# A change to a kernel

A Trainium2 kernel in Tile for eight cores. Each change is traced through the code before it is run; then its result is given, and at the end why.

## The kernel

This version passes the check below. Lines that stand in the diff are not repeated here, as marked.

~~~python
import numpy as np
import ml_dtypes
import concourse.bass as bass
import concourse.tile as tile
from concourse import mybir
F32 = mybir.dt.float32
BF = mybir.dt.bfloat16
I32 = mybir.dt.int32
ACT = mybir.ActivationFunctionType
ALU = mybir.AluOpType
AX = mybir.AxisListType
NEG = -1.0e30
EPS = 1e-5
SHIFT = 60.0
SH = ("core_a", "core_b", "hbm")
def input_shard_spec():
    return {
        "L0_ffn_experts_w1": (SH, None, None),
        "L0_ffn_experts_w2": (SH, None, None),
    }
def _tables():
    freqs = 10000.0 ** (-(np.arange(0, 256, 2, dtype=np.float32) / np.float32(256)))
    freqs = freqs[:8].astype(np.float32)
    tab = np.zeros((8, 128, 514), np.float32)
    msk = np.zeros((8, 128, 384), np.float32)
    p = np.arange(128)
    d = p % 32
    isk = d >= 16
    m = (d % 16) // 2
    r = p % 32
    sgn = np.where(d % 2 == 0, -1.0, 1.0)
    for c in range(8):
        t = (8 * np.arange(256) + c).astype(np.float32)
        ang = (t[None, :] * freqs[m][:, None]).astype(np.float32)
        tab[c, :, 0:256] = np.where(isk[:, None], np.cos(ang), 1.0)
        tab[c, :, 256:512] = np.where(isk[:, None], np.sin(ang) * sgn[:, None], 0.0)
        tab[c, :, 512] = isk
        tab[c, :, 513] = d == 0
        ck = np.repeat(np.arange(8), 32)
        ik = np.tile(np.arange(32), 8)
        msk[c, :, 0:256] = np.where(
            (8 * ik + ck)[None, :] > (8 * r + c)[:, None], NEG, 0.0)
        ck = np.repeat(np.arange(8), 16)
        ik = np.tile(np.arange(16), 8)
        msk[c, :, 256:384] = np.where(
            ((8 * ik + ck)[None, :] > (8 * r + c)[:, None]) & (r < 16)[:, None], NEG, 0.0)
    fix = np.zeros((128, 128 + 128 + 64), np.float32)
    fix[:, 0:128] = np.eye(128)
    fix[:, 128:256] = (r[:, None] == (np.arange(128) % 32)[None, :])
    fix[:, 256:320] = (r[:, None] == (np.arange(64) % 16)[None, :])
    return tab, msk.astype(ml_dtypes.bfloat16), fix.astype(ml_dtypes.bfloat16)
# ... lines 52 to 58 stand in the diff
    x_in = ins["L0_attn_x"]
    out = outs[0]
    tab_np, msk_np, fix_np = _tables()
    tab_d = nc.inline_tensor(tab_np.reshape(1024, 514), name="tabs")
    msk_d = nc.inline_tensor(msk_np.reshape(1024, 384), name="masks")
# ... lines 64 to 77 stand in the diff
        Y.dma_start(out=xt[:].unsqueeze(2), in_=xv[:, :, bass.ds(pid, 1), :])
        wk0 = cp.tile([128, 2, 64], BF, name="wk0")
        wv0 = cp.tile([128, 2, 64], BF, name="wv0")
        wq0 = cp.tile([128, 2, 256], BF, name="wq0")
        fix = cp.tile([128, 320], BF, name="fix")
        S.dma_start(out=fix[:], in_=fix_d[:, :])
# ... lines 84 to 92 stand in the diff
        w2r = cp.tile([128, 2, 8, 176], BF, name="w2r", tag="R2")
# ... lines 94 to 101 stand in the diff
        sdr = cp.tile([128, 2, 352], BF, name="sdr")
        gu = ins["L0_ffn_shared_gate_up"]
# ... lines 104 to 110 stand in the diff
        wq = cp.tile([128, 2, 4, 4, 32], BF, name="wq")
        V.memset(wq[:], 0.0)
        bkv = cp.tile([1, 4, 32], BF, name="bkv")
        bq = cp.tile([1, 4, 4, 32], BF, name="bq")
        V.memset(bq[:], 0.0)
        ones = cp.tile([1, 256], BF, name="ones")
        V.memset(ones[:], 1.0)
        cst = cp.tile([128, 4], F32, name="cst")
# ... lines 119 to 142 stand in the diff
            Y.dma_start(out=sur[:, 3 * half:3 * half + 2, :],
                        in_=gu[base:base + 256, :].rearrange("(k p) h -> p k h", p=128))
            Y.dma_start(out=sur[0:96, 3 * half + 2, :], in_=gu[base + 256:base + 352, :])
        Y.dma_start(out=sdr[:], in_=ins["L0_ffn_shared_down"].rearrange("(k p) i -> p k i", p=128))
        esel = cp.tile([64, 64, 16], BF, name="esel")
        G.tensor_copy(out=esel[:], in_=ident[0:64, 0:64].unsqueeze(2).broadcast_to([64, 64, 16]))
        def layernorm(srcs, dsts, tag):
            n = len(srcs)
            st = wp.tile([128, n, 6], F32, name="lnst", tag=f"lnst{tag}")
            mv = wp.tile([128, n, 2], F32, name="lnmv", tag=f"lnmv{tag}")
            rs = wp.tile([128, 2, n], F32, name="lnrs", tag=f"lnrs{tag}")
            for i in range(n):
                V.bn_stats(out=st[:, i], in_=srcs[i])
            for i in range(n):
                V.bn_aggr(out=mv[:, i], in_=st[:, i])
            V.tensor_scalar_add(out=rs[:, 0], in0=mv[:, :, 1], scalar1=EPS)
            G.tensor_tensor(out=rs[:, 1], in0=rs[:, 0], in1=cst[:, 2:2 + n], op=ALU.pow)
            for i in range(n):
                V.tensor_scalar(out=dsts[i], in0=srcs[i], scalar1=mv[:, i, 0:1], scalar2=rs[:, 1, i:i + 1],
                                op0=ALU.subtract, op1=ALU.mult)
        groups = [list(range(8))]
        kvm = cp.tile([128, 256], BF, name="kvm")
        kva = cp.tile([128, 8, 256], BF, name="kva")
        wpk = cp.tile([128, 11, 512], BF, name="wpk")
        wall = [cp.tile([128, 8, 512 * (e - s)], BF, name=f"wall{s}") for s, e in PIECES]
        ym = [cp.tile([128, 256], BF, name=f"ym{a}") for a in range(2)]
        ya = [cp.tile([128, 8, 256], BF, name=f"ya{a}") for a in range(2)]
        NP = len(PIECES)
        with tc.collective(replica_groups=groups,
                           shared_outs=[kva[:]] + [w[:] for w in wall] + [y[:] for y in ya],
                           sems=3 + NP) as cc:
# ... lines 174 to 186 stand in the diff
            T.matmul(pkv, lhsT=bkv[:].rearrange("p g d -> p (g d)"), rhs=ones[:], start=False, stop=True)
            t0 = wp.tile([128, 256], F32, name="t0", bufs=1)
            t1 = wp.tile([128, 256], F32, name="t1", bufs=1)
            V.stream_shuffle(out=t1[:], in_=pkv, mask=SWAP)
            V.tensor_tensor(out=t0[:], in0=pkv, in1=cosT, op=ALU.mult)
            V.tensor_tensor(out=t1[:], in0=t1[:], in1=sinT, op=ALU.mult)
            V.tensor_tensor(out=kvm[:], in0=t0[:], in1=t1[:], op=ALU.add)
            cc.remote_dma_broadcast_einops(kva[:], kvm[:], remote_sem=cc.sems[0],
                                           repeat="R p f -> S p R f")
            cc.wait_inc(cc.sems[0], 16, acquire=[kva[:]])
            q1 = cp.tile([128, 8, 4, 32], BF, name="q1")
# ... lines 198 to 204 stand in the diff
                    for k in range(2):
                        T.matmul(pq3[:, h, :], lhsT=wq[:, k, h].rearrange("p g d -> p (g d)"),
                                 rhs=xT[:, k, sl], start=(k == 0), stop=False)
                    T.matmul(pq3[:, h, :], lhsT=bq[:, h].rearrange("p g d -> p (g d)"),
                             rhs=ones[:, 0:128], start=False, stop=True)
                cosb = cosT[:, sl].unsqueeze(1).broadcast_to([128, 4, 128])
                sinb = sinT[:, sl].unsqueeze(1).broadcast_to([128, 4, 128])
                V.stream_shuffle(out=q0b[:].rearrange("p h t -> p (h t)"), in_=pq, mask=SWAP)
                V.tensor_tensor(out=q0a[:], in0=pq3, in1=cosb, op=ALU.mult)
                V.tensor_tensor(out=q0b[:], in0=q0b[:], in1=sinb, op=ALU.mult)
# ... lines 215 to 237 stand in the diff
            kau = cp.tile([128, 16, 8, 16], BF, name="kau", tag="R1")
            vau = cp.tile([128, 16, 4, 32], BF, name="vau", tag="R2")
            vre = cp.tile([128, 16, 8, 16], BF, name="vre")
            mpad = cp.tile([128, 8, 4, 32], BF, name="mpad")
            G.memset(mpad[:], 0.0)
            kv5 = kva[:].rearrange("p c (j i) -> p j c i", i=16)
            def p1_step(b, g):
                r = slice(32 * g, 32 * g + 32)
                if b == 0:
# ... lines 247 to 316 stand in the diff
            cbs = cp.tile([128, 8, 256], BF, name="cbs")
# ... lines 318 to 335 stand in the diff
                V.tensor_copy(out=lg[:], in_=pl)
                t8 = wp.tile([128, 8], F32, name="t8")
                V.max(out=t8[:], in_=lg[:])
                nm = wp.tile([128, 1], F32, name="nm")
                V.tensor_scalar_mul(out=nm[:], in0=t8[:, 0:1], scalar1=-1.0)
                ex = wp.tile([128, 64], F32, name="ex")
                S.activation(ex[:], lg[:], ACT.Exp, bias=nm[:])
                cu = wp.tile([128, 64], F32, name="cu")
                sm = wp.tile([128, 2], F32, name="sm")
                V.scalar_tensor_tensor(out=cu[:], in0=lg[:], scalar=t8[:, 5:6], in1=ex[:],
                                       op0=ALU.is_ge, op1=ALU.mult, accum_out=sm[:, 0:1])
# ... lines 347 to 375 stand in the diff
                        o = 352 * half + 128 * q
                        for k in range(2):
                            T.matmul(pg[half][0:n, 128 * q:128 * q + 128], lhsT=suT[:, k, o:o + n],
                                     rhs=xT2[:, k, sl], start=(k == 0), stop=(k == 1))
                for (p, c0, c1) in ((128, 0, 256), (96, 256, 384)):
                    sg = wp.tile([128, 384], F32, name="sg", bufs=1)
                    h3 = hs[:].rearrange("p q t -> p (q t)")
                    if a == 0:
                        S.activation(sg[0:p, c0:c1], pg[0][0:p, c0:c1], ACT.Tanh, scale=0.5)
                        V.scalar_tensor_tensor(out=sg[0:p, c0:c1], in0=sg[0:p, c0:c1], scalar=1.0,
                                               in1=pg[0][0:p, c0:c1], op0=ALU.add, op1=ALU.mult)
                        V.tensor_tensor(out=h3[0:p, c0:c1], in0=sg[0:p, c0:c1], in1=pg[1][0:p, c0:c1], op=ALU.mult)
                    else:
                        S.activation(sg[0:p, c0:c1], pg[0][0:p, c0:c1], ACT.Silu)
                        V.scalar_tensor_tensor(out=h3[0:p, c0:c1], in0=sg[0:p, c0:c1], scalar=2.0,
                                               in1=pg[1][0:p, c0:c1], op0=ALU.mult, op1=ALU.mult)
                def fin():
                    for q in range(3):
                        n = CH[q]
                        down(a, hs[0:n, q, :], sdT[0:n, q, :])
                return fin
            def ffn_up(a, u, g0, ng, ph):
                sl = slice(128 * a, 128 * a + 128)
                ph3 = ph.rearrange("p (g t) -> p g t", g=ng)
                for i in range(ng):
                    w = wsl(g0 + i, u)
# ... lines 402 to 411 stand in the diff
                else:
                    S.activation(hd[:, 0:ng], ph3, ACT.Silu)
                V.tensor_tensor(out=hc[:, 0:ng], in0=hd[:, 0:ng], in1=cbs[:, g0:g0 + ng, sl], op=ALU.mult)
                def fin(last=False):
                    for i in range(ng):
                        down(a, hc[:, i, :], wsl(g0 + i, u)[:, 256:512], last and i == ng - 1)
                return fin
            p1_order = [3, 2, 1, 0, 7, 6, 5, 4]
            for f in p1_steps(3):
                f()
            V.tensor_scalar(out=kau[:, 0:8], in0=kv5[:, 0:8], scalar1=tab[:, 512:513], scalar2=tab[:, 513:514],
                            op0=ALU.mult, op1=ALU.add)
# ... lines 424 to 430 stand in the diff
                              in_=pv_.rearrange("p j (g d) -> p j g d", g=4)[:, :, :, 0:16])
# ... lines 432 to 438 stand in the diff
                G.tensor_copy(out=vre[:, 8:16], in_=kv5[:, 8:16])
                vtrans(1)
# ... lines 441 to 515 stand in the diff
                cc.remote_dma_broadcast_einops(ya[a][:], ym[a][:], remote_sem=cc.sems[1 + NP + a],
                                               repeat="R p f -> S p R f")
# ... lines 518 to 533 stand in the diff
                f(True) if not pend else f()
            send(1)
~~~

## The check

Each version is built for the chip and then run in the instruction-level simulator with its race detector on. The run must end, and the outputs must be finite and agree with the reference within bounds. A version can fail by a data race, a semaphore race, a deadlock, NaN or inf, wrong values, a read of memory that it has not written, or a refusal by the build. The simulator fills memory that was never written with NaN and refuses most reads of bytes that still belong to an earlier tile. Tile gives a tile its slot at its first write; tiles of one tag take their slots in the order in which the code first writes them, while other ready work may be reordered; a deadlock over slots is found when the kernel is built.

## Change 1, to the kernel above

~~~diff
--- before.py
+++ after.py
@@ -52,7 +52,7 @@
 SWAP = [i ^ 1 for i in range(32)]
 SUMS = [16 + (i % 16) for i in range(32)]
 CH = [128, 128, 96]
-PIECES = [(0, 3), (3, 6), (6, 9), (9, 11)]
+PIECES = [(0, 2), (2, 4), (4, 8), (8, 11)]
 def kernel(tc, ins, outs):
     nc = tc.nc
     V, S, G, T, Y = nc.vector, nc.scalar, nc.gpsimd, nc.tensor, nc.sync
@@ -64,14 +64,17 @@
     fix_d = nc.inline_tensor(fix_np, name="fixed")
     with tc.sbuf_pool(name="const", bufs=1) as cp, \
             tc.sbuf_pool(name="work", bufs=2) as wp, \
-            tc.psum_pool(name="ps", bufs=1) as pp:
-        S4 = pp.tile([128, 4, 512], F32, name="S4")
-        PH = pp.tile([128, 2, 512], F32, name="PH")
-        AC = pp.tile([128, 512], F32, name="AC")
-        MB = pp.tile([128, 512], F32, name="MB")
-        S4b = S4[:].bitcast(BF)
-        PHb = PH[:].bitcast(BF)
-        MBb = MB[:].bitcast(BF)
+            tc.psum_pool(name="psS", bufs=2) as psS, \
+            tc.psum_pool(name="psP", bufs=2) as psP, \
+            tc.psum_pool(name="psY", bufs=1) as psY, \
+            tc.psum_pool(name="psV", bufs=1) as psV:
+        def big(dtype=F32, shape=(128, 2, 512)):
+            return psS.tile(list(shape), dtype, name="S", tag="S")
+        def ph_(dtype=F32, shape=(128, 512)):
+            return psP.tile(list(shape), dtype, name="P", tag="P")
+        def one(dtype=F32, shape=(128, 512)):
+            return psP.tile(list(shape), dtype, name="M", tag="P")
+        y0 = psY.tile([128, 256], F32, name="y0")
         pid = Y.partition_id()
         xt = cp.tile([128, 2, 256], BF, name="xt")
         xv = x_in[0].rearrange("(a p c) h -> p a c h", a=2, p=128, c=8)
@@ -84,9 +87,10 @@
         S.dma_start(out=wk0[:], in_=ins["L0_attn_Wk"].rearrange("(k p) n -> p k n", p=128))
         S.dma_start(out=wv0[:], in_=ins["L0_attn_Wv"].rearrange("(k p) n -> p k n", p=128))
         S.dma_start(out=wq0[:], in_=ins["L0_attn_Wq"].rearrange("(k p) n -> p k n", p=128))
-        S.preload_act_table_set("exp_and_others")
         tab = cp.tile([128, 514], F32, name="tab")
         Y.dma_start(out=tab[:], in_=tab_d[bass.ds(pid * 128, 128), :])
+        msk = cp.tile([128, 384], BF, name="msk")
+        Y.dma_start(out=msk[:], in_=msk_d[bass.ds(pid * 128, 128), :])
         w1r = cp.tile([128, 11, 256], BF, name="w1r", tag="R1")
         w1v = ins["L0_ffn_experts_w1"].rearrange("e i h -> (e i) h").rearrange("(p u) h -> p u h", u=11)
         Y.dma_start(out=w1r[:], in_=w1v)
@@ -94,8 +98,6 @@
         w2v = ins["L0_ffn_experts_w2"].rearrange("e (k p) i -> p k e i", p=128)
         for k in range(2):
             Y.dma_start(out=w2r[:, k], in_=w2v[:, k])
-        msk = cp.tile([128, 384], BF, name="msk")
-        Y.dma_start(out=msk[:], in_=msk_d[bass.ds(pid * 128, 128), :])
         wo = cp.tile([128, 4, 256], BF, name="wo")
         gwr = cp.tile([64, 256], BF, name="gwr")
         sur = cp.tile([128, 6, 256], BF, name="sur")
@@ -104,7 +106,7 @@
         ident = fix[:, 0:128]
         oh1 = fix[:, 128:256]
         oh2 = fix[:, 256:320]
-        V.memset(AC[:], 0.0)
+        V.memset(y0[:], 0.0)
         wrm = cp.tile([128, 512], BF, name="wrm")
         V.memset(wrm[:], 0.0)
         wkv = cp.tile([128, 2, 4, 32], BF, name="wkv")
@@ -119,24 +121,25 @@
         V.memset(cst[:, 0:1], 0.0)
         V.memset(cst[:, 1:2], -SHIFT)
         V.memset(cst[:, 2:4], -0.5)
-        G.dma_start(out=bkv[:, :, 16:32], in_=ins["L0_attn_bk"].rearrange("(g d) -> g d", g=4).unsqueeze(0))
-        G.dma_start(out=bkv[:, :, 0:16], in_=ins["L0_attn_bv"].rearrange("(g d) -> g d", g=4).unsqueeze(0))
-        for g in range(4):
-            G.dma_start(out=bq[:, :, g, 16:32],
-                        in_=ins["L0_attn_bq"][64 * g:64 * g + 64].rearrange("(h d) -> h d", h=4).unsqueeze(0))
+        S.dma_start(out=bkv[:, :, 16:32], in_=ins["L0_attn_bk"].rearrange("(g d) -> g d", g=4).unsqueeze(0))
+        S.dma_start(out=bkv[:, :, 0:16], in_=ins["L0_attn_bv"].rearrange("(g d) -> g d", g=4).unsqueeze(0))
+        S.dma_start(out=bq[0, :, :, 16:32],
+                    in_=ins["L0_attn_bq"].rearrange("(g h d) -> h g d", g=4, h=4))
+        S.preload_act_table_set("exp_and_others")
         G.memset(wo[:], 0.0)
         V.tensor_copy(out=wkv[:, :, :, 0:16], in_=wv0[:].rearrange("p k (g d) -> p k g d", g=4))
         V.tensor_copy(out=wkv[:, :, :, 16:32], in_=wk0[:].rearrange("p k (g d) -> p k g d", g=4))
         for k in range(2):
             V.tensor_copy(out=wq[:, k, :, :, 16:32], in_=wq0[:, k, :].rearrange("p (g h d) -> p h g d", g=4, h=4))
         def warm(n):
+            mw = big()[:, 0]
             for i in range(n):
-                T.matmul(MB[:], lhsT=wrm[:, 0:128], rhs=wrm[:], start=True, stop=True)
+                T.matmul(mw, lhsT=wrm[:, 0:128], rhs=wrm[:], start=True, stop=True)
         warm(14)
         for g in range(4):
-            G.dma_start(out=wo[32 * g:32 * g + 16, :, :],
+            Y.dma_start(out=wo[32 * g:32 * g + 16, :, :],
                         in_=ins["L0_attn_Wo"][64 * g:64 * g + 64, :].rearrange("(h d) n -> d h n", d=16))
-        G.dma_start(out=wo[16:32, 0, :], in_=ins["L0_attn_bo"][:].unsqueeze(0).broadcast_to([16, 256]))
+        Y.dma_start(out=wo[16:32, 0, :], in_=ins["L0_attn_bo"][:].unsqueeze(0).broadcast_to([16, 256]))
         Y.dma_start(out=gwr[:], in_=ins["L0_ffn_gate_w"][:, :])
         for half in range(2):
             base = 352 * half
@@ -174,13 +177,13 @@
             xn = cp.tile([128, 2, 256], BF, name="xn")
             xT = cp.tile([128, 2, 256], BF, name="xT")
             layernorm([xt[:, 0, :], xt[:, 1, :]], [xn[:, 0, :], xn[:, 1, :]], "0")
-            pt = PHb[:, 0, 0:512].rearrange("p (k a t) -> p k a t", k=2, a=2)
+            pt = one(BF, (128, 2, 2, 128))
             for a in range(2):
                 for k in range(2):
                     T.transpose(pt[:, k, a, :], xn[:, a, 128 * k:128 * k + 128], ident)
-            V.tensor_copy(out=xT[:], in_=PHb[:, 0, 0:512].rearrange("p (k t) -> p k t", k=2))
+            V.tensor_copy(out=xT[:], in_=pt[:].rearrange("p k a t -> p k (a t)"))
             cosT, sinT = tab[:, 0:256], tab[:, 256:512]
-            pkv = PH[:, 1, 0:256]
+            pkv = one(F32, (128, 256))[:]
             for k in range(2):
                 T.matmul(pkv, lhsT=wkv[:, k].rearrange("p g d -> p (g d)"), rhs=xT[:, k, :],
                          start=(k == 0), stop=False)
@@ -198,7 +201,8 @@
             q2 = cp.tile([128, 8, 4, 32], BF, name="q2")
             q0a = wp.tile([128, 4, 128], F32, name="q0a", bufs=1)
             q0b = wp.tile([128, 4, 128], F32, name="q0b", bufs=1)
-            def qproj(a, pq):
+            def qproj(a):
+                pq = ph_()[:]
                 sl = slice(128 * a, 128 * a + 128)
                 pq3 = pq.rearrange("p (h t) -> p h t", h=4)
                 for h in range(4):
@@ -215,23 +219,21 @@
                 V.tensor_tensor(out=q1[:, 4 * a:4 * a + 4].rearrange("p b h i -> p h b i"),
                                 in0=q0a[:].rearrange("p h (b i) -> p h b i", b=4),
                                 in1=q0b[:].rearrange("p h (b i) -> p h b i", b=4), op=ALU.add)
-            qproj(0, PH[:, 0, :])
-            def wtrans(u, half):
-                slot = (2 * u + half) % 16
-                o = S4b[:, slot // 4, 256 * (slot % 4):256 * (slot % 4) + 256]
-                for k in range(2):
-                    if half == 0:
-                        T.transpose(o[:, 128 * k:128 * k + 128], w1r[:, u, 128 * k:128 * k + 128], ident)
-                    else:
-                        T.transpose(o[:, 128 * k:128 * k + 128],
+            qproj(0)
+            def wtrans(u0):
+                n = min(2, 11 - u0)
+                o = ph_(BF, (128, 2, 512))
+                for i in range(n):
+                    u = u0 + i
+                    for k in range(2):
+                        T.transpose(o[:, i, 128 * k:128 * k + 128], w1r[:, u, 128 * k:128 * k + 128], ident)
+                    for k in range(2):
+                        T.transpose(o[:, i, 256 + 128 * k:384 + 128 * k],
                                     w2r[:, k].rearrange("p e (r u) -> p (e r) u", u=11)[:, :, u], ident)
-                if half == 1:
-                    s2 = (2 * u) % 16
-                    S.copy(wpk[:, u, :], S4b[:, s2 // 4, 256 * (s2 % 4):256 * (s2 % 4) + 512])
+                S.copy(wpk[:, u0:u0 + n, :], o[:, 0:n, :])
             for i, (us, ue) in enumerate(PIECES):
-                for u in range(us, ue):
-                    wtrans(u, 0)
-                    wtrans(u, 1)
+                for u in range(us, ue, 2):
+                    wtrans(u)
                 cc.remote_dma_broadcast_einops(wall[i][:], wpk[:, us:ue, :].rearrange("p u f -> p (u f)"),
                                                remote_sem=cc.sems[1 + i], repeat="R p f -> S p R f")
                 cc.wait_inc(cc.sems[1 + i], 16, acquire=[wall[i][:]])
@@ -247,70 +249,72 @@
                     ck, ni, cs = 8, 32, 1
                 else:
                     ck, ni, cs = 2, 32 * b + 32, 4
-                o = MB[:, 0:ck * ni].rearrange("p (c i) -> p c i", c=ck)
+                mb = one()
+                o = mb[:, 0:ck * ni].rearrange("p (c i) -> p c i", c=ck)
                 T.matmul(o, lhsT=q1[r, b].rearrange("p h i -> p (h i)"),
                          rhs=kva[r, ::cs, 0:ni], start=True, stop=False)
                 T.matmul(o[:, :, ni - 32:ni], lhsT=oh1[r, :],
                          rhs=msk[r, 0:256].rearrange("p (c i) -> p c i", c=8)[:, ::cs],
                          start=False, stop=True)
-                V.tensor_reduce(out=mpad[:, b, g, 0:1], in_=MB[:, 0:ck * ni], axis=AX.X, op=ALU.max, negate=True)
+                V.tensor_reduce(out=mpad[:, b, g, 0:1], in_=mb[:, 0:ck * ni], axis=AX.X, op=ALU.max, negate=True)
             def p1_fin(b):
-                T.transpose(MBb[:, 0:128], mpad[:, b].rearrange("p g d -> p (g d)"), ident)
-                V.tensor_tensor(out=q2[:, b], in0=MBb[:, 0:128].rearrange("p (h i) -> p h i", h=4),
+                mt = one(BF, (128, 128))
+                T.transpose(mt[:], mpad[:, b].rearrange("p g d -> p (g d)"), ident)
+                V.tensor_tensor(out=q2[:, b], in0=mt[:].rearrange("p (h i) -> p h i", h=4),
                                 in1=q1[:, b], op=ALU.add)
             def p1_steps(b):
                 return [lambda g=g: p1_step(b, g) for g in range(4)] + [lambda: p1_fin(b)]
             on = cp.tile([128, 4, 256], BF, name="on")
             sr = cp.tile([128, 2, 4, 128], F32, name="sr")
-            cnt = {"s": 0}
-            def qk(b, jp, bias):
-                half = cnt["s"] % 2
-                cnt["s"] += 1
+            pvs = {}
+            def qk(b, js, gp, bias):
                 nj = 2 * b + 2
-                s2 = S4[:, :, 256 * half:256 * half + 256]
-                pb = wp.tile([128, 4, 256], BF, name="pb", bufs=3)
+                s2 = big()
+                pb = wp.tile([128, 2, 512], BF, name="pb", tag="pb", bufs=6)
                 n = 0
-                for jj in range(2):
-                    j = 2 * jp + jj
+                for jj, j in enumerate(js):
                     lh = j == nj - 1
                     w = 64 if lh else 128
-                    for g in range(4):
-                        r = slice(32 * g, 32 * g + 32)
+                    for gg in range(2):
+                        r = slice(64 * gp + 32 * gg, 64 * gp + 32 * gg + 32)
                         qs = q2[r, b, :, 16:32] if lh else q2[r, b]
-                        T.matmul(s2[:, g, 128 * jj:128 * jj + w].rearrange("p (h i) -> p h i", h=4),
+                        T.matmul(s2[:, gg, 128 * jj:128 * jj + w].rearrange("p (h i) -> p h i", h=4),
                                  lhsT=kau[r, j].rearrange("p c i -> p (c i)"), rhs=qs,
                                  start=True, stop=(j < nj - 2))
                     if j >= nj - 2:
-                        for g in range(4):
-                            r = slice(32 * g, 32 * g + 32)
-                            o = s2[:, g, 128 * jj:128 * jj + w]
+                        for gg in range(2):
+                            r = slice(64 * gp + 32 * gg, 64 * gp + 32 * gg + 32)
+                            o = s2[:, gg, 128 * jj:128 * jj + w]
                             o = o if lh else o.rearrange("p (h i) -> p h i", h=4)[:, :, 0:16]
                             rh = oh2[r, :] if lh else oh2[r, :].rearrange("p (h i) -> p h i", h=4)
                             T.matmul(o, lhsT=msk[r, 256:384], rhs=rh, start=False, stop=True)
                     n += w
                 S.activation(pb[:, :, 0:n], s2[:, :, 0:n], ACT.Exp, bias=bias)
                 return pb
-            def pvmm(b, jp, pb):
+            def pvmm(b, js, pbs):
                 nj = 2 * b + 2
-                pv = AC[:, 256 + 128 * (b % 2):384 + 128 * (b % 2)]
-                for jj in range(2):
-                    j = 2 * jp + jj
+                if js[0] == 0:
+                    pvs[b] = psV.tile([128, 256], F32, name="pv", tag="pv")
+                    V.memset(pvs[b][:, 0:128], 0.0)
+                pv = pvs[b][:, 0:128]
+                for jj, j in enumerate(js):
                     lh = j == nj - 1
                     w = 64 if lh else 128
                     for g in range(4):
                         o = pv[32 * g:32 * g + 32, :]
                         o = o.rearrange("p (h i) -> p h i", h=4)[:, :, 16:32] if lh else o
-                        rh = pb[:, g, 128 * jj:128 * jj + w]
+                        rh = pbs[g // 2][:, g % 2, 128 * jj:128 * jj + w]
                         rh = rh.rearrange("p (h i) -> p h i", h=4) if lh else rh
                         T.matmul(o, lhsT=vau[:, j, g, :], rhs=rh, start=False, stop=lh,
                                  skip_group_check=True)
-                if jp == b:
+                if js[-1] == nj - 1:
                     bb = b % 4
-                    V.stream_shuffle(out=sr[:, 0, bb], in_=pv, mask=SUMS)
+                    pc = wp.tile([128, 128], F32, name="pvc")
+                    V.tensor_copy(out=pc[:], in_=pv)
+                    V.stream_shuffle(out=sr[:, 0, bb], in_=pc[:], mask=SUMS)
                     V.reciprocal(out=sr[:, 1, bb], in_=sr[:, 0, bb])
-                    V.tensor_tensor(out=on[:, :, 32 * b:32 * b + 32], in0=pv.rearrange("p (h i) -> p h i", h=4),
+                    V.tensor_tensor(out=on[:, :, 32 * b:32 * b + 32], in0=pc[:].rearrange("p (h i) -> p h i", h=4),
                                     in1=sr[:, 1, bb].rearrange("p (h i) -> p h i", h=4), op=ALU.mult)
-                    V.memset(pv, 0.0)
             x2 = cp.tile([128, 2, 256], F32, name="x2")
             xn2 = cp.tile([128, 2, 256], BF, name="xn2")
             xT2 = cp.tile([128, 2, 256], BF, name="xT2")
@@ -318,18 +322,18 @@
             suT = cp.tile([128, 2, 704], BF, name="suT")
             sdT = cp.tile([128, 3, 256], BF, name="sdT")
             gT = cp.tile([128, 2, 64], BF, name="gT")
-            def post(a, scale, bank):
+            def post(a, scale):
                 sl = slice(128 * a, 128 * a + 128)
-                pa = MB[:, 0:256]
+                pa = one(F32, (128, 256))[:]
                 for h in range(4):
                     T.matmul(pa, lhsT=on[:, h, sl], rhs=wo[:, h, :], start=(h == 0), stop=(h == 3))
                 V.tensor_tensor(out=x2[:, a, :], in0=pa, in1=xt[:, a, :], op=ALU.add)
                 layernorm([x2[:, a, :]], [xn2[:, a, :]], f"p{a}")
-                p2 = MBb[:, 512:768].rearrange("p (k t) -> p k t", k=2)
+                p2 = one(BF, (128, 2, 128))[:]
                 for k in range(2):
                     T.transpose(p2[:, k, :], xn2[:, a, 128 * k:128 * k + 128], ident)
                 V.tensor_copy(out=xT2[:, :, sl], in_=p2)
-                pl = MB[:, 384:448]
+                pl = one(F32, (128, 64))[:]
                 for k in range(2):
                     T.matmul(pl, lhsT=xT2[:, k, sl], rhs=gT[:, k, :], start=(k == 0), stop=(k == 1))
                 lg = wp.tile([128, 64], F32, name="lg")
@@ -347,29 +351,30 @@
                 V.reciprocal(out=sm[:, 1:2], in_=sm[:, 0:1])
                 cb = wp.tile([128, 64], BF, name="cb")
                 V.tensor_scalar(out=cb[:], in0=cu[:], scalar1=sm[:, 1:2], scalar2=scale, op0=ALU.mult, op1=ALU.mult)
-                T.transpose(MBb[0:64, 896:1024], cb[:], ident)
+                pc_ = one(BF, (128, 128))
+                T.transpose(pc_[0:64, :], cb[:], ident)
                 cT = wp.tile([64, 128], BF, name="cT")
-                V.tensor_copy(out=cT[:], in_=MBb[0:64, 896:1024])
+                V.tensor_copy(out=cT[:], in_=pc_[0:64, :])
                 for hf in range(2):
-                    pc = bank(hf).rearrange("p (g t) -> p g t", g=4)
+                    pc = one(F32, (128, 4, 128))
                     for g in range(4):
                         e0 = 8 * (4 * hf + g)
                         T.matmul(pc[:, g, :], lhsT=esel[:, e0:e0 + 8, :].rearrange("p e r -> p (e r)"), rhs=cT[:],
                                  start=True, stop=True)
-                    V.tensor_copy(out=cbs[:, 4 * hf:4 * hf + 4, sl], in_=pc)
+                    V.tensor_copy(out=cbs[:, 4 * hf:4 * hf + 4, sl], in_=pc[:])
             def wsl(g, u):
                 i = [k for k, (s, e) in enumerate(PIECES) if s <= u < e][0]
                 o = 512 * (u - PIECES[i][0])
                 return wall[i][:, g, o:o + 512]
-            yps = [AC[:, 0:256], MB[:, 0:256]]
+            yps = [y0[:], None]
             started = [True, False]
             def down(a, lhs, rhs, last=False):
                 T.matmul(yps[a], lhsT=lhs, rhs=rhs, start=not started[a], stop=last, skip_group_check=True)
                 started[a] = True
-            def shared_up(a, bank):
+            def shared_up(a):
                 sl = slice(128 * a, 128 * a + 128)
-                hs = wp.tile([128, 3, 128], BF, name="hss")
-                pg = [bank(0), bank(1)]
+                hs = wp.tile([128, 3, 128], BF, name="hss", bufs=1)
+                pg = [ph_()[:], ph_()[:]]
                 for half in range(2):
                     for q in range(3):
                         n = CH[q]
@@ -402,10 +407,14 @@
                     for k in range(2):
                         T.matmul(ph3[:, i, :], lhsT=w[:, 128 * k:128 * k + 128], rhs=xT2[:, k, sl],
                                  start=(k == 0), stop=(k == 1))
-                hc = wp.tile([128, 4, 128], BF, name="hc", bufs=6)
-                hd = wp.tile([128, 4, 128], BF, name="hd", bufs=3)
+                if ng == 8:
+                    hc = wp.tile([128, ng, 128], BF, name="hc8", tag="pb", bufs=6)
+                    hd = wp.tile([128, ng, 128], BF, name="hd8", tag="pb", bufs=6)
+                else:
+                    hc = wp.tile([128, ng, 128], BF, name="hc", bufs=3)
+                    hd = wp.tile([128, ng, 128], BF, name="hd", bufs=2)
                 if a == 0:
-                    hb = wp.tile([128, 4, 128], F32, name="hb", bufs=2)
+                    hb = wp.tile([128, ng, 128], F32, name="hb", bufs=2)
                     S.activation(hb[:, 0:ng], ph3, ACT.Tanh, scale=0.5)
                     V.scalar_tensor_tensor(out=hd[:, 0:ng], in0=hb[:, 0:ng], scalar=1.0, in1=ph3,
                                            op0=ALU.add, op1=ALU.mult)
@@ -424,7 +433,7 @@
             G.tensor_copy(out=vre[:, 0:8], in_=kv5[:, 0:8])
             G.memset(vau[:], 1.0)
             def vtrans(h):
-                pv_ = PHb[:, h, :].rearrange("p (j s) -> p j s", j=8)
+                pv_ = ph_(BF, (128, 8, 128))[:]
                 for j in range(8):
                     T.transpose(pv_[:, j, :], vre[:, 8 * h + j].rearrange("p c i -> p (c i)"), ident)
                 V.tensor_copy(out=vau[:, 8 * h:8 * h + 8, :, 0:16],
@@ -432,7 +441,7 @@
             vtrans(0)
             side = []
             side += p1_steps(2) + p1_steps(1) + p1_steps(0)
-            side.append(lambda: qproj(1, PH[:, 0, :]))
+            side.append(lambda: qproj(1))
             def late_keys():
                 V.tensor_scalar(out=kau[:, 8:16], in0=kv5[:, 8:16], scalar1=tab[:, 512:513],
                                 scalar2=tab[:, 513:514], op0=ALU.mult, op1=ALU.add)
@@ -441,75 +450,73 @@
             side.append(late_keys)
             def shared_prep1():
                 for k in range(2):
-                    o_ = PHb[:, k, 0:704]
+                    o_ = ph_(BF, (128, 1024))
                     for q in range(6):
                         n = CH[q % 3]
                         o = 352 * (q // 3) + 128 * (q % 3)
                         T.transpose(o_[:, o:o + n], sur[0:n, q, 128 * k:128 * k + 128], ident[0:n, 0:n])
-                    V.tensor_copy(out=suT[:, k, :], in_=o_)
+                    V.tensor_copy(out=suT[:, k, :], in_=o_[:, 0:704])
             def shared_prep2():
+                o_ = ph_(BF, (128, 1024))
                 for q in range(3):
                     n = CH[q]
                     for k in range(2):
-                        T.transpose(PHb[0:n, 0, 256 * q + 128 * k:256 * q + 128 * k + 128],
+                        T.transpose(o_[0:n, 256 * q + 128 * k:256 * q + 128 * k + 128],
                                     sdr[:, k, 128 * q:128 * q + n], ident)
-                V.tensor_scalar_mul(out=sdT[:, 0:2, :], in0=PHb[:, 0, 0:512].rearrange("p (q n) -> p q n", q=2),
+                for k in range(2):
+                    T.transpose(o_[:, 768 + 64 * k:832 + 64 * k], gwr[:, 128 * k:128 * k + 128], ident[0:64, 0:64])
+                V.tensor_scalar_mul(out=sdT[:, 0:2, :], in0=o_[:, 0:512].rearrange("p (q n) -> p q n", q=2),
                                     scalar1=0.5)
-                V.tensor_scalar_mul(out=sdT[0:96, 2, :], in0=PHb[0:96, 0, 512:768], scalar1=0.5)
-                for k in range(2):
-                    T.transpose(PHb[:, 1, 64 * k:64 * k + 64], gwr[:, 128 * k:128 * k + 128], ident[0:64, 0:64])
-                V.tensor_copy(out=gT[:], in_=PHb[:, 1, 0:128].rearrange("p (k n) -> p k n", k=2))
+                V.tensor_scalar_mul(out=sdT[0:96, 2, :], in0=o_[0:96, 512:768], scalar1=0.5)
+                V.tensor_copy(out=gT[:], in_=o_[:, 768:896].rearrange("p (k n) -> p k n", k=2))
                 V.tensor_scalar_mul(out=wo[:], in0=wo[:], scalar1=1.0 / 16.0)
             side += p1_steps(7)
             side += [shared_prep1, shared_prep2]
             side += p1_steps(6)
-            work0 = [(b, jp) for b in (3, 2, 1, 0) for jp in range(b + 1)]
-            work1 = [(b, jp) for b in (7, 6, 5, 4) for jp in range(b + 1)]
+            def pairs(bs):
+                return [(b, list(range(j0, min(j0 + 4, 2 * b + 2)))) for b in bs for j0 in range(0, 2 * b + 2, 4)]
+            work0, work1 = pairs((3, 2, 1, 0)), pairs((7, 6, 5, 4))
             work = work0 + work1
-            sidx = {(2, 0): 5, (1, 0): 10, (0, 0): 15, (7, 0): 22, (6, 0): 29, (5, 0): 34, (4, 0): 39}
             side += p1_steps(5) + p1_steps(4)
-            phc = {"n": 0}
-            def bank0(_=None):
-                phc["n"] += 1
-                return PH[:, phc["n"] % 2, :]
+            need = {2: 5, 1: 10, 0: 15, 7: 22, 6: 29, 5: 34, 4: 39}
             ffn0 = [(u, 4 * h) for u in range(11) for h in range(2)]
             pend = []
             def ffn0_step():
-                if not ffn0:
-                    return
-                u, g0 = ffn0.pop(0)
-                pend.append(ffn_up(0, u, g0, 4, bank0()))
+                if ffn0:
+                    u, g0 = ffn0.pop(0)
+                    pend.append(ffn_up(0, u, g0, 4, ph_()[:]))
                 if len(pend) > 2:
                     pend.pop(0)()
+            st = {"done": 0}
+            def advance(upto):
+                while st["done"] < min(upto, len(side)):
+                    side[st["done"]]()
+                    st["done"] += 1
             hist = []
-            done = 0
-            nside = len(side)
-            hold = 5
-            def advance(upto):
-                nonlocal done
-                while done < min(upto, nside):
-                    side[done]()
-                    done += 1
-            for i, (b, jp) in enumerate(work):
-                if (b, jp) in sidx:
-                    advance(sidx[(b, jp)])
-                else:
-                    advance(done + 2)
-                hist.append((b, jp, qk(b, jp, cst[:, 1:2])))
-                if len(hist) > 2:
+            hold = 4
+            for i, (b, js) in enumerate(work):
+                if js[0] == 0 and b in need:
+                    advance(need[b])
+                pbs = [qk(b, js, 0, cst[:, 1:2])]
+                advance(st["done"] + 2)
+                if i > len(work0) + 2 and len(ffn0) > hold:
+                    ffn0_step()
+                pbs.append(qk(b, js, 1, cst[:, 1:2]))
+                advance(st["done"] + 2)
+                hist.append((b, js, pbs))
+                if len(hist) > 1:
                     pvmm(*hist.pop(0))
-                if i == len(work0) + 2:
-                    post(0, 0.5, bank0)
-                    pend.append(shared_up(0, bank0))
-                if i > len(work0) + 3 and len(ffn0) > hold:
+                if i == len(work0) + 1:
+                    post(0, 0.5)
+                    pend.append(shared_up(0))
+                if i > len(work0) + 2 and len(ffn0) > hold:
                     ffn0_step()
             while hist:
                 pvmm(*hist.pop(0))
-            post(1, 1.0, lambda h: S4[:, h, :])
-            while ffn0:
-                ffn0_step()
-            while pend:
-                pend.pop(0)(*([True] if not pend and False else []))
+            post(1, 1.0)
+            while ffn0 or pend:
+                ffn0_step() if ffn0 else pend.pop(0)()
+            yps[1] = psV.tile([128, 256], F32, name="y1", tag="pv")[:]
             ov = out[0].rearrange("(a p c) h -> p a c h", a=2, p=128, c=8)
             def send(a):
                 V.tensor_tensor(out=ym[a][:], in0=yps[a], in1=x2[:, a, :], op=ALU.add)
@@ -518,16 +525,14 @@
                 cc.wait_inc(cc.sems[1 + NP + a], 16, acquire=[ya[a][:]])
                 Y.dma_start(out=ov[:, a], in_=ya[a][:])
             send(0)
-            bk = {"n": 1}
-            def bank1(_=None):
-                bk["n"] += 1
-                i = bk["n"] % 6
-                return S4[:, i, :] if i < 4 else PH[:, i - 4, :]
-            pend.append(shared_up(1, bank1))
-            ffn1 = [(u, 4 * h) for u in range(11) for h in range(2)]
-            for (u, g0) in ffn1:
-                pend.append(ffn_up(1, u, g0, 4, bank1()))
-                if len(pend) > 3:
+            pend.append(shared_up(1))
+            for u in range(11):
+                if u % 3 == 2:
+                    for g0 in (0, 4):
+                        pend.append(ffn_up(1, u, g0, 4, ph_()[:]))
+                else:
+                    pend.append(ffn_up(1, u, 0, 8, big()[:].rearrange("p a b -> p (a b)")))
+                while len(pend) > 2:
                     pend.pop(0)()
             while pend:
                 f = pend.pop(0)
~~~

### Trace

1. Hunks in order.
 - PIECES becomes (0,2),(2,4),(4,8),(8,11).
 - The fixed PSUM tiles S4, PH, AC, MB become pools: psS tag "S" (2 slots), psP tag "P" (2 slots, used by both `ph_` and `one`), psY `y0`, psV tag "pv".
 - The msk load and the table preload move; AC's memset becomes y0's.
 - Bias DMAs go from G to S, with one bq DMA through `bq[0, :, :, 16:32]`; Wo/bo DMAs go to Y; warm uses `big`.
 - Layernorm transposes, pkv and qproj use "P"; wtrans handles two u at once.
 - p1, qk (split by gp) and pvmm (own accumulator, SBUF copy `pc`) are rewritten.
 - post, shared_up and down change banks; ffn_up gains ng=8 with tag "pb".
 - vtrans, the preps, the schedule, yps[1] and the tail loop change.

2. PSUM space. A "S" tile is 2×512×4 B = 4 KiB, two banks; two slots take 4. "P" takes 2, y0 1, pv 1. That totals 8 of 8. Every bf16 "P" shape is at most 1024 elements, 2 KiB, so one bank.

3. SBUF space, which is tight. Const, each tile rounded up to 32 B:
 - xt, wk0, wv0, wq0, fix 3200; tab 2080; msk 768; R1 and R2 5632 each: 17312.
 - wo 2048, gwr 512, sur 3072, sdr 1408, wrm 1024, wkv 512, wq 2048, bkv 256, bq 1024, ones 512, cst 32: 29760.
 - esel 2048, kvm 512, kva 4096, wpk 11264, walls 90112, ym 1024, ya 8192: 147008.
 - xn and xT 2048, q1 and q2 4096, vre 4096, mpad 2048, on 2048, sr 4096, x2/xn2/xT2 4096, cbs 4096, suT 2816, sdT 1536, gT 256: 178240.
 
 Work: layernorm 640, t0/t1 2048, q0a/q0b 4096, pb 6×2048 = 12288, pvc 1024, router tiles 2496, hss 768, sg 1536, hc 3072, hd 2048, hb 4096, which is 34112. The total is 212352. The Trainium skill's SBUF page gives about 208 KiB usable, 212992. That leaves a few hundred bytes: it fits, with little to spare for anything the builder itself reserves.

4. Pieces. `for u in range(us, ue, 2)` gives 0; 2; 4,6; 8,10. With `n = min(2, 11 - u0)`, u0=10 takes one. No pair crosses a piece. The o layout is w1 at 0:256 and w2 at 256:512, which is what wsl readers slice. NP stays 4, so semaphore indices are unchanged.

5. bq DMA. `bq[0, :, :, 16:32]` has shape (h,g,d) = 4×4×16, and the source rearranged "h g d" has the same shape, g stride 64, h stride 16. Values land as the per-g loop placed them, if the integer index keeps partition 0 as the place. Does dropping the dimension let h pose as the partition dim? The notation allows `tile[0, :]` as a first row; how a dropped partition dim lowers is not printed. This stays an open risk. The move to S means no cast is available; the weights already load through S and Y into BF tiles, but the bias dtype is not printed.

6. "P" slots. A third tile must wait until one of the two slots is released, so does any code hold both slots across a later first write? p1_step, p1_fin, qproj, vtrans, the preps and ffn_up each write and read one tile. post goes pa, p2, pl, pc_, pc, pc, each read before the next is written. shared_up holds two, `pg = [ph_()[:], ph_()[:]]`, and both are read before another "P" write. No slot cycle forms.

7. qk banks and row tiles. Different row tiles of TensorE in one tiling mode, writing one bank and quadrant with nothing to order them, would collide. For gp=0, gg=0 uses rows 0:32 into bank 0 and gg=1 uses rows 32:64 into bank 1; gp=1 uses another "S" tile. The mask matmul uses the same `r` as its scores, so each bank sees one row tile per lifetime, and slot reuse waits for the Exp read.
 Bits: each j starts with start=True, clearing the bank, but j's mask add precedes j+1's start, and finished columns keep their data. Widths for b=2, js=[4,5]: 128+64 = 192 = n, all written before Exp. For b=7 four full j give 512, exactly a bank.

8. pvmm. pv is memset, then matmuls use start=False. By the PSUM page, a zero seed is right whether the bits are set or clear. For the second b the bits are set and the data zeroed again. `pbs[g // 2][:, g % 2, ...]` matches r = 64gp+32gg. The lag keeps b's in order, so `pvs[b]` finishes before the next allocation. pc is fully written from pv before the shuffle, and the `on` multiply has both SBUF inputs starting at partition 0.
 y1 reuses tag pv after b=4's last read and starts with start=True. y0's bank never sees a start.

9. Schedule. work0 has 2+2+1+1 = 6 items and work1 has 4+4+3+3 = 14. side has 15+1+1+5+2+5+10 = 39 entries. done after i=0..7 is 4, 8, 12, 16, 20, 24, 28, 32. Needs are b=2 at i=2 (5 against 8), b=1 at i=4 (10 against 16), b=0 at i=5 (15 against 20), b=7 at i=6 (22 against 24). late_keys is entry 17, so kau and vau 8:16 exist. post(0) at i=7 needs both preps (24): met. `on` for b=0 is popped at i=6. ffn0 starts at i=9, after cbs.

10. Buffers held by closures. pb: at most 4 live of 6. hc, a=0: when ffn_up n+3 runs, pend holds only n+1 and n+2, so 3 slots suffice. a=1: u=2 adds two hc with pend reaching 4; at u=5 both earlier hc have been popped. hc8/hd8 take two of six "pb" slots per step; step n+3 of that kind finds n popped. hss with one buffer: the a=0 fin runs before shared_up(1), since `while ffn0 or pend` drains.

11. ng=8. `big()` flattened gives 1024 columns; i=0..3 fall in bank 0 and 4..7 in bank 1, so no matmul crosses a bank. hb is allocated only for a=0, with ng=4. The last closure is u=10's and receives True, so y1's stop falls at i=7.

12. Preps. o_ columns 0:704, then 0:512, 512:768 on 96 partitions, and 768:896 are written exactly where they are read. All are bf16 even-length unit-step transposes starting on 4-byte boundaries, which the PSUM page says land properly.

13. Weighing. No data, slot or accumulation fault was found. The riskiest new access is `bq[0, :, :, 16:32]`, closed only by matching shapes and the row notation; second is the SBUF margin of a few hundred bytes. The riskiest accumulator, pv, is closed by `V.memset(pvs[b][:, 0:128], 0.0)`. The forecast is a pass.

Verdict before the run: it passes the check (chance of passing: 76 in 100).

### Result

The version was refused by the build.

~~~text
ValueError: I-155: neuron-cc cannot compile the DMA traced at kernel.py:147. Its destination access pattern on bq_145 is [[128, 4], [32, 4], [1, 16]] ([step, count] in elements, after Bass reshaped it to match the other side), starting at element 16. Dim 0 has a step of 128, but dim 0 on SB visits partitions, which are 512 elements apart in this tensor. To stay inside one partition, make that partition dim 0 with a count of 1 and put the steps in later dims, for example tile[p : p + 1, :].rearrange("o (a b) -> o a b", b=...). To visit several partitions, step a multiple of 512 elements, or issue one DMA for each step of dim 0.
~~~

## Trying a fix

Step 5 left open whether h poses as partitions in `bq[0, :, :, 16:32]`; the refusal settles it: its destination dim 0 is [128, 4], h's step, against 512 elements per partition. The repair keeps partition 0 as dim 0 and issues one DMA per g, the form that built before from G, now from S.

~~~diff
--- before.py
+++ after.py
@@ -124,6 +124,7 @@
         S.dma_start(out=bkv[:, :, 16:32], in_=ins["L0_attn_bk"].rearrange("(g d) -> g d", g=4).unsqueeze(0))
         S.dma_start(out=bkv[:, :, 0:16], in_=ins["L0_attn_bv"].rearrange("(g d) -> g d", g=4).unsqueeze(0))
-        S.dma_start(out=bq[0, :, :, 16:32],
-                    in_=ins["L0_attn_bq"].rearrange("(g h d) -> h g d", g=4, h=4))
+        for g in range(4):
+            S.dma_start(out=bq[:, :, g, 16:32],
+                        in_=ins["L0_attn_bq"][64 * g:64 * g + 64].rearrange("(h d) -> h d", h=4).unsqueeze(0))
         S.preload_act_table_set("exp_and_others")
         G.memset(wo[:], 0.0)
~~~

Each destination is now `bq[:, :, g, 16:32]`, with partition count 1 in dim 0 and the h step in a later dim, the form that the kernel before the change built. The four DMAs fill disjoint columns, so the values match. The patch takes no memory. The refusal may have hidden a later fault: the SBUF total counted in step 3 leaves a few hundred bytes, and the new PSUM slots and shared tag "pb" remain unrun. A pass is likelier than not. Chance of passing: 70 in 100.

The patched version passed the check.

The run confirms that four loads with the partition dimension kept pass the build and the simulated check; the patched version was not run on a chip. The four loads that had built before the change were issued from G; this run is the first to show them built from S. The patch cures the fault. It gives up the single `bq` DMA, while the move to the S queue stays. The risks that the forecast named, the margin of a few hundred bytes and the new slots and tags, did not show as failures.

## Why change 1 failed

On SBUF, dim 0 of a DMA's access pattern visits partitions, so it must step whole partitions or have a count of 1, and steps inside a partition belong in later dims. The Trainium skill's DMA page agrees: the DGE takes the partition from dim 0 only. Before the change, the loads through `bq[:, :, g, 16:32]` kept the one-partition dimension first, with `.unsqueeze(0)` on the source to match.

On a chip. The build refuses this version, so no program exists and nothing reaches a chip.

The trace in hindsight. Step 5 asked the right question, "Does dropping the dimension let h pose as the partition dim?", and then left it open, saying that the lowering "is not printed". Step 13 called it "closed only by matching shapes and the row notation" and forecast a pass. Equal shapes (4×4×16 on both sides) say nothing about steps.

The allocation `bq = cp.tile([1, 4, 4, 32], BF, name="bq")` gives the steps: 128 elements for h and 32 for g, in a partition row of 512. The `:` that the replaced lines kept in front is still there in the two `bkv` loads beside them.

Step 3's space total and step 10's count of `hc` buffers hold. The patched version adds no tile, so the counted margin of a few hundred bytes is unchanged, and it passed. No second fault showed.

To carry over. When a change reindexes or reshapes a DMA's SBUF side, for example with an integer on the partition dimension, write out its [step, count] list from the tile's shape: dim 0 must step whole partitions or have a count of 1, and matching shapes on the two sides do not show that.
